# A change to a kernel

A Trainium2 kernel in raw Bass for eight cores. Each change is traced through the code before it is run; then its result is given, and at the end why.

## The inputs

From the reference program:

~~~python
kernel_name = 'mk_seq_preln_d1_jaxref_1024_330d30'
def setup_inputs(seed: int = 0):
    np.random.seed(seed)
    _w = jnp.asarray
    def _L0_attn_setup():
        import jax, jax.numpy as jnp
        import numpy as np
        KEY_DIM = 64
        key = jax.random.key(seed)
        ks = jax.random.split(key, 5)
        B, N, D, H, K, V = (2, 2048, 1024, 16, 64, 64)
        scale = 0.02
        return {'x': jax.random.normal(ks[0], (B, N, D), dtype=jnp.float32), 'query_proj': jax.random.normal(ks[1], (H, K, D), dtype=jnp.float32) * scale, 'key_proj': jax.random.normal(ks[2], (D, K), dtype=jnp.float32) * scale, 'value_proj': jax.random.normal(ks[3], (D, V), dtype=jnp.float32) * scale, 'output_proj': jax.random.normal(ks[4], (D, H, V), dtype=jnp.float32) * scale}
    _L0_attn_in = _L0_attn_setup()
    def _L0_ffn_setup():
        import jax, jax.numpy as jnp
        import numpy as np
        D_MODEL = 1024
        M = 64
        INNER = 16
        key = jax.random.key(seed)
        ks = jax.random.split(key, 9)
        def init(k, shape, fan_in):
            bound = 1.0 / np.sqrt(fan_in)
            return jax.random.uniform(k, shape, jnp.float32, -bound, bound)
        x = jax.random.normal(ks[0], (16, 4096, D_MODEL), dtype=jnp.float32)
        Win = init(ks[1], (D_MODEL, M), D_MODEL)
        bin_ = init(ks[2], (M,), D_MODEL)
        W1 = init(ks[3], (M, INNER), 1)
        b1 = init(ks[4], (M, INNER), 1)
        W2 = init(ks[5], (M, INNER), INNER)
        b2 = init(ks[6], (M,), INNER)
        Wout = init(ks[7], (M, D_MODEL), M)
        bout = init(ks[8], (D_MODEL,), M)
        return {'x': x, 'Win': Win, 'bin_': bin_, 'W1': W1, 'b1': b1, 'W2': W2, 'b2': b2, 'Wout': Wout, 'bout': bout}
    _L0_ffn_in = _L0_ffn_setup()
    _d = {
        "L0_attn_x": _L0_attn_in["x"],
        "L0_attn_query_proj": _L0_attn_in["query_proj"],
        "L0_attn_key_proj": _L0_attn_in["key_proj"],
        "L0_attn_value_proj": _L0_attn_in["value_proj"],
        "L0_attn_output_proj": _L0_attn_in["output_proj"],
        "L0_ffn_Win": _L0_ffn_in["Win"],
        "L0_ffn_bin_": _L0_ffn_in["bin_"],
        "L0_ffn_W1": _L0_ffn_in["W1"],
        "L0_ffn_b1": _L0_ffn_in["b1"],
        "L0_ffn_W2": _L0_ffn_in["W2"],
        "L0_ffn_b2": _L0_ffn_in["b2"],
        "L0_ffn_Wout": _L0_ffn_in["Wout"],
        "L0_ffn_bout": _L0_ffn_in["bout"],
    }
    _x0 = _d["L0_attn_x"]
    _d["L0_attn_x"] = jax.random.normal(jax.random.fold_in(jax.random.key(seed), 1), (4, 4096, 1024), dtype=_x0.dtype)
    del _x0
    return _d
~~~

## The kernel

This version passes the check below. Parts that the changes do not touch are left out, as marked.

~~~python
import contextlib
import numpy as np
import ml_dtypes
import concourse.bass as bass
import concourse.mybir as mybir
from concourse.bass_utils import run_bass_kernel_spmd
from concourse.alu_op_type import AluOpType as ALU
F32 = mybir.dt.float32
BF16 = mybir.dt.bfloat16
AF = mybir.ActivationFunctionType
D = 1024
DCH = 8
NOWN = 2048
NFULL = 4096
NHP = 8
NK = 4
NTW = 512
NTILES = 32
NSLAB = 8
OTILES = 16
EPS = 1e-5
NPT = 8
SEGS = [(0, hp, 4 * sl, 4 * sl + 4) for sl in range(2) for hp in range(4)]
SEGS += [(0, hp, 0, 8) for hp in range(4, NHP)]
SEGS += [(0, hp, 4 * sl, 4 * sl + 4) for sl in range(2, NSLAB) for hp in range(NHP)]
SEGS += [(k, hp, 0, 32) for k in range(1, NK) for hp in range(NHP)]
SEG_AT = [0]
for _k, _hp, _a, _b in SEGS:
    SEG_AT.append(SEG_AT[-1] + _b - _a)
NG = SEG_AT[-1]
SEG_OF = [s for s in range(len(SEGS)) for _ in range(SEG_AT[s + 1] - SEG_AT[s])]
LAST = NK - 1
GROUPS = [[4 * b + t for t in range(4)] for b in range(LAST)] + [[12, 13], [14, 15]]
GROUP_OF = {t: gi for gi, ts in enumerate(GROUPS) for t in ts}
def last_part(s):
    return SEGS[s][3] == 32
def queries_of(s):
    k, i, a, b = SEGS[s]
    return [("Q", k, c) for c in ([i] if k < LAST else [2 * (i % 4), 2 * (i % 4) + 1])]
def pv_at(s, r):
    d = 1 if SEGS[s][0] == 0 else 2
    if r < d:
        return []
    if r < 3 * d:
        return list(range(3 * (r - d), 3 * (r - d) + 3))
    return [2 * r, 2 * r + 1]
def phase_a_order():
    def q(k, *chunks):
        return [("Q", k, c) for c in chunks]
    o = [("V", 0, 0)] + q(0, 1, 2, 3) + [("K", 1, 0), ("V", 1, 0)] + q(0, 4, 5, 6, 7)
    for s in range(2, NSLAB):
        o += [("K", s, 0), ("V", s, 0)]
    return o + q(1, *range(NHP))
def output_parts(b):
    op = [[("op", 4 * b + t, h) for h in range(2)] for t in range(4)]
    fo = [("fo", 4 * b + t, h) for t in range(4) for h in range(2)]
    return op + [[], [("s2", b, 0)], fo[0:4], fo[4:8]]
# ... lines 58 to 74 left out
USES = phase_a_order() + later_order()
USE_NO = {u: n for n, u in enumerate(USES)}
def slab_buf(s):
    return s if s < 4 else 4 if s % 2 == 0 else 0
def heads_moved(n):
    k = 8 * LAST
    return 16 * (n // 2 + 1) if n < k else 16 * (k // 2) + 32 * ((n - k) // 2 + 1)
AHEAD = [4, 4, 4, 3, 2, 0]
AHEAD_1 = [4, 4, 2, 1, 0, 0]
class Dry:
    def wait_ge(self, *a, **k):
        return self
    then_inc = matmul = transpose = tensor_copy = tensor_scalar = tensor_tensor = wait_ge
    scalar_tensor_tensor = bn_stats = bn_aggr = wait_ge
SLOT = 92
SCORES = 22
SWITCH = 20
HALF = 12
PIECE = 22
PE_LAG = 25
DVE_LAG = 40
TR_LAG = 6
def pace(pe_side, dve_side):
# ... lines 98 to 100 left out
    def note(name, value, later=0):
        at[name, value] = now[0] + later
        if name in ("trd", "otd"):
            moves.append((name, value - 1))
    def ok(need, lag):
        return all(v <= 0 or at.get((name, v), 1 << 30) <= now[0] - lag for name, v in need)
# ... lines 107 to 109 left out
    def run(which, gen, where):
        counts[where][now[0]] = counts[where].get(now[0], 0) + 1
        head[which] = next(gen, None)
    def force(want, where):
        n = 0
        while not ok(want, -TR_LAG):
            mm = [("smd", v) for name, v in want if name == "sev"]
            if not ok(mm, 0) and ok(head["pe"], -TR_LAG):
                run("pe", pe, "pe" + where)
                n += 1
            else:
                assert head["dve"] is not None and ok(head["dve"][0], -TR_LAG), (now, head)
                run("dve", dve, "dve" + where)
        return n
    pe_lag = dve_lag = 0
    for g in range(-2, NG + 1):
        now[0] = g
        forced = 0
        if g + 2 < NG:
            s = SEG_OF[g + 2]
            mc = SEGS[s][2] + g + 2 - SEG_AT[s]
            want = [("sev", USE_NO.get(q, -1) + 1) for q in queries_of(s)]
            want.append(("sev", USE_NO.get(("K", mc // 4, 0), -1) + 1))
            if g == -2:
                want.append(("sev", USE_NO["V", 0, 0] + 1))
# ... lines 135 to 141 left out
        if g < 0 or g >= NG:
            continue
        s = SEG_OF[g]
        halves = pv_at(s, g - SEG_AT[s])
        forced += force([("sev", USE_NO["V", (SEGS[s][2] + h // 2) // 4, 0] + 1) for h in halves], "_v")
        pe_lag = min(pe_lag + PIECE * forced, PE_LAG)
        t = SCORES + HALF * len(halves) + (SWITCH if halves or forced else 0)
        switch = 0 if halves or forced else SWITCH
        while head["pe"] is not None and ok(head["pe"], 1):
            if pe_lag + t + switch + PIECE - SLOT > PE_LAG:
                break
            run("pe", pe, "pe")
            t += switch + PIECE
            switch = 0
        pe_lag = max(0, pe_lag + t - SLOT)
        room = SLOT + (0 if g + 1 in SEG_AT else DVE_LAG)
        while head["dve"] is not None and ok(head["dve"][0], 1) and dve_lag + head["dve"][1] <= room:
            dve_lag += head["dve"][1]
            run("dve", dve, "dve")
        dve_lag = max(0, dve_lag - SLOT)
    return counts, moves
def build_nc():
    nc = bass.Bass("TRN2", target_bir_lowering=False)
    x_own = nc.dram_tensor("x_own", [NOWN, D], F32, kind="ExternalInput").ap()
    x_oth = nc.dram_tensor("x_oth", [NOWN, D], F32, kind="ExternalInput").ap()
    wq_d = nc.dram_tensor("wq", [NHP, 128, DCH * 128], F32, kind="ExternalInput").ap()
    wk_d = nc.dram_tensor("wk", [128, DCH * 64], F32, kind="ExternalInput").ap()
    wv_d = nc.dram_tensor("wv", [128, DCH * 64], F32, kind="ExternalInput").ap()
    wp_d = nc.dram_tensor("wp", [128, DCH * D], F32, kind="ExternalInput").ap()
    win_d = nc.dram_tensor("win2", [128, DCH * 128], F32, kind="ExternalInput").ap()
    wout_d = nc.dram_tensor("wout2", [128, D], F32, kind="ExternalInput").ap()
    w1p_d = nc.dram_tensor("w1p", [128, 8], F32, kind="ExternalInput").ap()
    b1p_d = nc.dram_tensor("b1p", [128, 8], F32, kind="ExternalInput").ap()
    w2p_d = nc.dram_tensor("w2p", [128, 8], F32, kind="ExternalInput").ap()
    bin2_d = nc.dram_tensor("bin2", [128, 1], F32, kind="ExternalInput").ap()
    b2h_d = nc.dram_tensor("b2h", [128, 1], F32, kind="ExternalInput").ap()
    bout_d = nc.dram_tensor("boutbc", [128, D], F32, kind="ExternalInput").ap()
    ident_d = nc.dram_tensor("ident", [128, 128], BF16, kind="ExternalInput").ap()
    out_d = nc.dram_tensor("out", [NOWN, D], F32, kind="ExternalOutput").ap()
    xo_r = x_own.rearrange("(t p) d -> t p d", p=128)
    xt_r = x_oth.rearrange("(t p) d -> t p d", p=128)
    out_r = out_d.rearrange("(t p) d -> t p d", p=128)
    def xtile(i):
        return xo_r[i] if i < OTILES else xt_r[i - OTILES]
    st = contextlib.ExitStack()
    with st:
        def sbuf(name, shape, dt):
            return st.enter_context(nc.sbuf_tensor(name, shape, dt))
        def psum(name, shape):
            return st.enter_context(nc.psum_tensor(name, shape, F32))
        def sem(name):
            return st.enter_context(nc.semaphore("sem_" + name))
        wqb = sbuf("wqb", [128, NHP, DCH, 128], BF16)
        xtra = sbuf("xtra", [128, 4, D], F32)
        wpb = xtra[:, :, :].rearrange("p t d -> p (t d)").bitcast(BF16).rearrange("p (c d) -> p c d", d=D)
        wkb = sbuf("wkb", [128, DCH, 128], BF16)
        wvb = sbuf("wvb", [128, DCH, 64], BF16)
        winb = sbuf("winb", [128, DCH, 128], BF16)
        woutb = sbuf("woutb", [128, D], BF16)
        identb = sbuf("identb", [128, 128], BF16)
        boutbc = sbuf("boutbc_s", [128, D], F32)
        ones1 = sbuf("ones1", [1, 128], F32)
        w1p = sbuf("w1p_s", [128, 8], F32)
        b1p = sbuf("b1p_s", [128, 8], F32)
        b1adj = sbuf("b1adj", [128, 8], F32)
        w2p = sbuf("w2p_s", [128, 8], F32)
        bin2 = sbuf("bin2_s", [128, 1], F32)
        b2h = sbuf("b2h_s", [128, 1], F32)
        mhalf = sbuf("mhalf", [128, 1], F32)
        lnst = sbuf("lnst", [128, 4, 12], F32)
        lnmv = sbuf("lnmv", [128, 4, 2], F32)
        lnve = sbuf("lnve", [128, 4, 1], F32)
        rstd = sbuf("rstd", [128, 4, 1], F32)
        k2t = sbuf("k2t", [128, NFULL], BF16)
        vab = sbuf("vab", [128, 32, 65], BF16)
        r1t = sbuf("r1t", [128, 5, DCH, NTW], BF16)
        qt = sbuf("qt", [128, 2, NHP, NTW], BF16)
        ot = sbuf("ot", [128, 2, NHP, NTW], BF16)
        ptu = sbuf("ptu", [128, NPT, 1024], BF16)
        xbuf = sbuf("xbuf", [128, 4, D], F32)
        r1u = sbuf("r1u", [128, 4, D], BF16)
        oacc = sbuf("oacc", [128, NHP, 2, 260], F32)
        zrec = sbuf("zrec", [128, 2, 2, 4, 1], F32)
# ... lines 225 to 231 left out
        warm = sbuf("warm", [128, 1], F32)
        r2t = r1t[:, 4]
        sps = [psum("spa", [128, 1024]), psum("spb", [128, 1024])]
        obk = psum("ob", [128, 1024])
# ... lines 236 to 238 left out
        small = sem("small_loads")
        xl = [sem(f"xload{q}") for q in range(4)]
        xol = [sem(f"xload_pool{q}") for q in range(4)]
        xtl = [sem(f"xtra_load{q}") for q in range(4)]
        wkl, wvl, wpl, winl, woutl = (sem(n + "_load") for n in ("wk", "wv", "wp", "win", "wout"))
        wql = [sem(f"wq_load{c}") for c in range(NHP)]
        boutl = sem("bout_load")
# ... lines 246 to 248 left out
        veps = sem("var_eps")
        rsd = sem("rstd_set")
        bad = sem("bout_added")
        b1s = sem("b1adj_set")
        bns = sem("bn_stats")
        agg = sem("ln_aggr")
        nrm = sem("normed")
        sev = sem("side_evac")
        oev = sem("o_evac")
# ... lines 258 to 277 left out
        wkd = sem("wk_doubled")
        ptr = sem("first_transposed")
        pta = sem("first_transposes_moved_act")
        ptv = sem("first_transposes_moved_dve")
        kmm = sem("first_k_mm")
        kev = sem("first_k_evac")
        qmm = sem("first_q_mm")
        qev = sem("first_q_evac")
        pvd = sem("pv_mm")
        trl = [sem(f"tile_transposed{q}") for q in range(4)]
        otl = [sem(f"heads_transposed{q}") for q in range(2)]
        def wait_x(e, li):
            if 4 <= li < 8:
                e.wait_ge(xtl[li - 4], 16)
            elif li >= NTILES + 4:
                e.wait_ge(xol[li % 4], 16 * ((li - NTILES) // 4))
            else:
                e.wait_ge(xl[li % 4], 16 * (li // 4 + (li < 4)))
        def xt(li):
            return xtra[:, li - 4, :] if 4 <= li < 8 else xbuf[:, li % 4, :]
        def wait_ev(e, n):
            if n >= 0:
                e.wait_ge(sev, n + 1)
        kbank = [sps[1][:, 512:640], obk[:, 0:128]]
        qbank = [obk[:, 512 + 128 * i:640 + 128 * i] for i in range(3)] + [sps[1][:, 0:128]]
        def pe_side(te, note):
            for n, (kind, a, b) in enumerate(USES):
                bank = side[n % 2]
                free = ("sev", n - 1)
                if kind == "K":
                    yield [free, ("trd", 4 * a + 4)]
                    wait_ev(te, n - 2)
                    for q in range(4):
                        te.wait_ge(trl[q], 16 * a)
                    for j in range(DCH):
                        if j:
                            yield []
                        r = te.matmul(bank[:], wkb[:, j, :], r1t[:, slab_buf(a), j, :],
                                      start=(j == 0), stop=(j == DCH - 1))
                elif kind == "V":
                    yield [free]
                    if a == 0:
                        te.wait_ge(wvl, 16)
                    wait_ev(te, n - 2)
                    for sl in range(4):
                        if sl:
                            yield []
                        for j in range(DCH):
                            r = te.matmul(bank[:, sl * 64:(sl + 1) * 64],
                                          r1t[:, slab_buf(a), j, sl * 128:(sl + 1) * 128],
                                          wvb[:, j, :], start=(j == 0), stop=(j == DCH - 1))
                elif kind == "Q":
                    yield [free, ("onr", 8 * (a - 2) + b + 1 if a >= 2 else 0)]
                    if a == 0:
                        te.wait_ge(wql[b], 16)
                    wait_ev(te, n - 2)
                    for j in range(DCH):
                        if j:
                            yield []
                        r = te.matmul(bank[:], wqb[:, b, j, :], r1t[:, a, j, :],
                                      start=(j == 0), stop=(j == DCH - 1))
                elif kind == "ot":
                    yield [free, ("onr", 8 * a + b + 1)]
                    wait_ev(te, n - 2)
                    te.wait_ge(onr, 8 * a + b + 1)
                    view = bank[:, :].bitcast(BF16)
                    for c in range(4):
                        r = te.transpose(view[:, c * 128:(c + 1) * 128], on[:, b % 2, c, :], identb[:])
                elif kind in ("op", "oq"):
                    blk, t = a // 4, a % 4
                    heads = NHP if kind == "op" else NHP - 2
                    done = 8 * blk + ({12: 3, 14: 6}[a // 2 * 2] if blk == LAST else NHP - 1)
                    yield [free, ("otd", done + 1)]
                    if a == 0 and b == 0:
                        te.wait_ge(wpl, 16)
                    wait_ev(te, n - 2)
                    te.wait_ge(otl[done % 2], heads_moved(done))
                    te.wait_ge(otl[1 - done % 2], heads_moved(done - 1))
                    for c in range(heads):
                        if c:
                            yield []
                        r = te.matmul(bank[:], ot[:, blk % 2, c, t * 128:(t + 1) * 128],
                                      wpb[:, c, b * 512:(b + 1) * 512],
                                      start=(c == 0), stop=(c == heads - 1))
                elif kind == "s2":
                    li = NTILES + GROUPS[a][-1]
                    yield [free, ("trd", li + 1)]
                    if a == 0:
                        te.wait_ge(winl, 16)
                    wait_ev(te, n - 2)
                    for t in GROUPS[a]:
                        te.wait_ge(trl[t % 4], 16 * ((NTILES + t) // 4))
                    for j in range(DCH):
                        if j:
                            yield []
                        w = 128 * len(GROUPS[a])
                        r = te.matmul(bank[:, 0:w], winb[:, j, :], r2t[:, j, 0:w],
                                      start=(j == 0), stop=(j == DCH - 1))
                else:
                    gi, t = GROUP_OF[a], a % 4
                    yield [free, ("g2c", gi + 1)]
                    if a == 0 and b == 0:
                        te.wait_ge(woutl, 16)
                    wait_ev(te, n - 2)
                    te.wait_ge(g2c, gi + 1)
                    r = te.matmul(bank[:], g2b[:, t * 128:(t + 1) * 128],
                                  woutb[:, b * 512:(b + 1) * 512], start=True, stop=True)
                r.then_inc(smd, 1)
                note("smd", n + 1)
        def pv_half(te, s, h):
            k, hp, a, b = SEGS[s]
            n = SEG_AT[s + 1] - SEG_AT[s]
            i, hd = h // 2, h % 2
            g = SEG_AT[s] + i
            for c in range(4):
                r = te.matmul(osum[:, hd, c * 65:(c + 1) * 65],
                              ptu[:, g % NPT, hd * 512 + c * 128:hd * 512 + (c + 1) * 128],
                              vab[:, a + i, :], start=(i == 0 and c == 0), stop=(i == n - 1),
                              skip_group_check=True)
            if h == 2 * n - 1:
                r.then_inc(pvd, 1)
        def ln_stats_a(v, li):
            q = li % 4
            wait_x(v, li)
            v.bn_stats(lnst[:, q, 0:6], xt(li)[:, 0:512])
        def ln_stats_b(v, li):
            q = li % 4
            v.bn_stats(lnst[:, q, 6:12], xt(li)[:, 512:1024]).then_inc(bns, 1)
            v.wait_ge(bns, li + 1)
            v.bn_aggr(lnmv[:, q, :], lnst[:, q, :]).then_inc(agg, 1)
        def ln_stats(v, li):
            ln_stats_a(v, li)
            ln_stats_b(v, li)
        def ln_norm(v, li):
            q = li % 4
            v.wait_ge(rsd, li + 1)
            if 4 <= li < 8:
                v.wait_ge(ptr, li - 3)
            elif li >= 8:
                v.wait_ge(trl[q], 16 * (li // 4 - 1))
            v.tensor_scalar(r1u[:, q, :], xt(li), lnmv[:, q, 0:1], rstd[:, q, :],
                            op0=ALU.subtract, op1=ALU.mult).then_inc(nrm, 1)
        def dve_side(v, note):
            stats = norms = 4
            late = []
            for n, (kind, a, b) in enumerate(USES):
                ahead = [4 * u[1] + (AHEAD[d] if u[1] > 1 else AHEAD_1[d])
                         for d, u in enumerate(USES[n:n + 6]) if u[0] == "K"]
                while ahead and norms < max(ahead):
                    if stats <= min(norms + 1, NTILES - 1):
                        yield [], 70
                        ln_stats_a(v, stats)
                        yield [], 90
                        ln_stats_b(v, stats)
                        stats += 1
                        note("agg", stats)
                    else:
                        yield [("agg", norms + 1)], 82
                        ln_norm(v, norms)
                        norms += 1
                        note("trd", norms, TR_LAG)
                bank = side[n % 2]
                yield [("smd", n + 1)], 42 if kind in ("V", "ot") else 70
                v.wait_ge(smd, n + 1)
                if kind == "K":
                    v.tensor_copy(k2t[:, a * 512:(a + 1) * 512], bank[:]).then_inc(sev, 1)
                elif kind == "V":
                    v.tensor_copy(vab[:, 4 * a:4 * a + 4, 0:64],
                                  bank[:, 0:256].rearrange("p (m d) -> p m d", d=64)).then_inc(sev, 1)
                elif kind == "Q":
                    v.tensor_copy(qt[:, a % 2, b, :], bank[:]).then_inc(sev, 1)
                elif kind == "ot":
                    i, q0 = b % 4, 256 * (b // 4)
                    v.tensor_copy(ot[:, a % 2, 2 * i:2 * i + 2, q0:q0 + 256],
                                  bank[:, :].bitcast(BF16)[:, 0:512].rearrange("p (c t) -> p c t", c=2)
                                  ).then_inc(sev, 1)
                elif kind in ("op", "oq"):
                    t = a % 4
                    if b == 0:
                        wait_x(v, NTILES + a)
                    xh = xbuf[:, t, b * 512:(b + 1) * 512]
                    v.tensor_tensor(xh, xh, bank[:], op=ALU.add).then_inc(sev, 1)
                elif kind == "s2":
                    w = 128 * len(GROUPS[a])
                    v.tensor_copy(s2sb[:, 0:w], bank[:, 0:w]).then_inc(sev, 1)
                else:
                    t = a % 4
                    xh = xbuf[:, t, b * 512:(b + 1) * 512]
                    v.tensor_tensor(xh, xh, bank[:], op=ALU.add).then_inc(sev, 1)
                    note("sev", n + 1)
                    yield [], 70
                    v.wait_ge(sev, n + 1)
                    if a == 0 and b == 0:
                        v.wait_ge(boutl, 16)
                    v.tensor_tensor(xh, xh, boutbc[:, b * 512:(b + 1) * 512], op=ALU.add).then_inc(bad, 1)
# ... lines 473 to 492 left out
                if kind == "s2":
                    f = 16 * a
                    v.wait_ge(sev, n + 1)
                    for p in range(8):
# ... lines 497 to 499 left out
                        v.tensor_scalar(z, s2sb[:, 0:w], w1p[:, p:p + 1], b1adj[:, p:p + 1],
                                        op0=ALU.mult, op1=ALU.add).then_inc(ffn, 1)
                        yield [], 60
                        v.wait_ge(ffn, f + 2 * p + 1)
                        v.tensor_scalar(hh, z, 0.0, w2p[:, p:p + 1], op0=ALU.max,
                                        op1=ALU.mult).then_inc(ffn, 1)
                        if p:
                            yield [], 75
# ... lines 508 to 519 left out
        def run(gen, n):
            for _ in range(n):
                next(gen, None)
        block = st.enter_context(nc.Block())
        @block.tensor
        def _(te):
# ... lines 526 to 528 left out
            for step in range(5):
                if step < 4:
                    te.wait_ge(nrm, step + 1)
                    if step >= 2:
                        te.wait_ge(pta, step - 1)
                    view = side[step % 2][:, :].bitcast(BF16)
                    for j in range(DCH):
                        r = te.transpose(view[:, j * 128:(j + 1) * 128],
                                         r1u[:, step, j * 128:(j + 1) * 128], identb[:])
                    r.then_inc(ptr, 1)
                i = step - 1
                if i < 0:
# ... lines 541 to 560 left out
            for g in range(-2, NG):
# ... lines 562 to 565 left out
                if g + 2 < NG:
# ... lines 567 to 569 left out
                    if r == 0 and s > 0:
                        wait_ev(te, max(USE_NO.get(q, -1) for q in queries_of(s)))
                    if s == 0:
                        te.wait_ge(kev, min(r + 2, 4))
                    elif k == 0 and hp == 0 and (a + r) % 4 == 0:
                        wait_ev(te, USE_NO["K", (a + r) // 4, 0])
# ... lines 576 to 588 left out
                else:
                    te.wait_ge(ex, g + 1)
                run(gen, counts["pe_v"].get(g, 0))
                if g >= 0:
                    s = SEG_OF[g]
                    k, hp, a, b = SEGS[s]
                    for h in pv_at(s, g - SEG_AT[s]):
                        if h == 0 and s > 0:
                            before = SEGS[s - 1]
                            if before[0] == 0:
                                te.wait_ge(oev, s)
                            else:
                                te.wait_ge(onr, 8 * before[0] + before[1] + 1)
                        if k == 0 and hp == 0 and h % 8 == 0:
                            wait_ev(te, USE_NO["V", (a + h // 2) // 4, 0])
                        pv_half(te, s, h)
                run(gen, counts["pe"].get(g, 0))
            run(gen, 1 << 20)
            wait_ev(te, USE_NO["ot", LAST, NHP - 1])
            for t in GROUPS[-1]:
                for h in range(2):
                    for c in (NHP - 2, NHP - 1):
                        r = te.matmul(sps[t % 2][:, h * 512:(h + 1) * 512],
                                      ot[:, LAST % 2, c, t % 4 * 128:(t % 4 + 1) * 128],
                                      wpb[:, c, h * 512:(h + 1) * 512], start=(c == NHP - 2),
                                      stop=(c == NHP - 1))
                r.then_inc(opt, 1)
            for n, t in enumerate(GROUPS[-1]):
                te.wait_ge(xad, n + 1)
                for h in range(2):
                    te.matmul(sps[t % 2][:, h * 512:(h + 1) * 512], ones1[:],
                              boutbc[0:1, h * 512:(h + 1) * 512], start=True, stop=False)
                te.wait_ge(nrm, NTILES + t + 1)
                view = side[n][:, :].bitcast(BF16)
                for j in range(DCH):
                    r = te.transpose(view[:, j * 128:(j + 1) * 128], r1u[:, t % 4, j * 128:(j + 1) * 128],
                                     identb[:])
                r.then_inc(rtt, 1)
            te.wait_ge(rta, 1)
            te.wait_ge(rtv, 1)
            for j in range(DCH):
                r = te.matmul(obk[:, 0:256], winb[:, j, :], r2t[:, j, 256:512],
                              start=(j == 0), stop=(j == DCH - 1))
            r.then_inc(s2t, 1)
            te.wait_ge(g2c, len(GROUPS))
# ... lines 634 to 638 left out
        def o_out(v, s):
# ... lines 640 to 646 left out
            if last_part(s):
# ... lines 648 to 656 left out
                r = v.tensor_tensor(on[:, n % 2].rearrange("p c (h e) -> p h c e", h=2),
                                    src[:, :, :, 0:64], zrec[:, n % 2].to_broadcast([128, 2, 4, 64]),
                                    op=ALU.mult)
                r.then_inc(onr, 1)
        @block.vector
        def _(v):
            ln_stats(v, 0)
            ln_stats(v, 1)
            ln_norm(v, 0)
            ln_norm(v, 1)
            ln_stats(v, 2)
            ln_norm(v, 2)
            ln_stats(v, 3)
            ln_norm(v, 3)
            v.wait_ge(ptr, 4)
            v.tensor_copy(r1t[:, 0, :, 384:512],
                          side[1][:, :].bitcast(BF16).rearrange("p (j t) -> p j t", t=128)).then_inc(ptv, 1)
            v.wait_ge(qmm, 1)
            v.tensor_copy(qt[:, 0, 0, 0:384], obk[:, 512:896]).then_inc(qev, 1)
            v.wait_ge(qmm, 2)
            v.tensor_copy(qt[:, 0, 0, 384:512], qbank[3]).then_inc(qev, 1)
            gen = dve_side(v, lambda *a: None)
            next(gen)
            for g in range(-2, NG + 1):
                run(gen, counts["dve_s"].get(g, 0))
                if g > 0 and g in SEG_AT:
                    o_out(v, SEG_AT.index(g) - 1)
                if g == SEG_AT[32]:
                    v.wait_ge(small, 16 * 5)
                    v.scalar_tensor_tensor(b1adj[:], w1p[:], bin2[:], b1p[:], op0=ALU.mult, op1=ALU.add)
                run(gen, counts["dve_v"].get(g, 0))
                run(gen, counts["dve"].get(g, 0))
            run(gen, 1 << 20)
            for n, t in enumerate(GROUPS[-1]):
                li = NTILES + t
                v.wait_ge(opt, n + 1)
                v.tensor_tensor(xbuf[:, t % 4, :], xbuf[:, t % 4, :], sps[t % 2][:], op=ALU.add).then_inc(xad, 1)
                v.wait_ge(xad, n + 1)
                ln_stats(v, li)
                ln_norm(v, li)
            v.wait_ge(rtt, 2)
            v.tensor_copy(r2t[:, :, 384:512], side[1][:, :].bitcast(BF16).rearrange("p (j t) -> p j t", t=128)
                          ).then_inc(rtv, 1)
            for p in range(8):
                v.wait_ge(rel, p + 1)
                dst = g2b[:, 256:512] if p == 7 else gacc[p % 2][:, 0:256]
                if p == 0:
                    v.tensor_scalar(dst, zt[p % 4], w2p[:, p:p + 1], b2h[:], op0=ALU.mult,
                                    op1=ALU.add).then_inc(gtl, 1)
                else:
                    v.wait_ge(gtl, p)
                    v.scalar_tensor_tensor(dst, zt[p % 4], w2p[:, p:p + 1], gacc[(p + 1) % 2][:, 0:256],
                                           op0=ALU.mult, op1=ALU.add).then_inc(g2c if p == 7 else gtl, 1)
            for t in GROUPS[-1]:
                for h in range(2):
                    v.wait_ge(fot, 2 * (t - GROUPS[-1][0]) + h + 1)
                    xh = xbuf[:, t % 4, h * 512:(h + 1) * 512]
                    v.tensor_tensor(xh, xh, sps[t % 2][:, h * 512:(h + 1) * 512], op=ALU.add).then_inc(oad, 1)
        @block.scalar
        def _(sc):
            sc.wait_ge(wset, 1)
            sc.activation(warm[:], warm[:], AF.Exp)
            sc.wait_ge(wkl, 16)
            sc.activation(wkb[:, :, 64:128], wkb[:, :, 0:64], AF.Copy).then_inc(wkd, 1)
            for step in range(5):
                if step < 3:
                    sc.wait_ge(ptr, step + 1)
                    sc.activation(r1t[:, 0, :, step * 128:(step + 1) * 128],
                                  side[step % 2][:, :].bitcast(BF16).rearrange("p (j t) -> p j t", t=128),
                                  AF.Copy).then_inc(pta, 1)
                i = step - 1
                if i >= 0:
                    sc.wait_ge(kmm, i + 1)
                    sc.activation(k2t[:, i * 128:(i + 1) * 128], kbank[i % 2], AF.Copy).then_inc(kev, 1)
            for g in range(NG):
                sc.wait_ge(smm, g + 1)
                sc.activation(ptu[:, g % NPT, :], sps[g % 2][:], AF.Exp, scale=0.125).then_inc(ex, 1)
            sc.wait_ge(rtt, 1)
            sc.activation(r2t[:, :, 256:384], side[0][:, :].bitcast(BF16).rearrange("p (j t) -> p j t", t=128),
                          AF.Copy).then_inc(rta, 1)
            sc.wait_ge(s2t, 1)
            for p in range(8):
                if p >= 4:
                    sc.wait_ge(gtl, p - 3)
                sc.activation(zt[p % 4], obk[:, 0:256], AF.Relu, bias=b1adj[:, p:p + 1],
                              scale=w1p[:, p:p + 1]).then_inc(rel, 1)
            for n, t in enumerate(GROUPS[-1]):
                sc.wait_ge(oad, 2 * n + 2)
                sc.dma_start(out_r[t][:, 512:1024], xbuf[:, t % 4, 512:1024]).then_inc(osa, 16)
            sc.wait_ge(osa, 32)
        def rstd_of(e, li):
            q = li % 4
            e.wait_ge(agg, li + 1)
            e.tensor_scalar(lnve[:, q, :], lnmv[:, q, 1:2], EPS, None, op0=ALU.add).then_inc(veps, 1)
            e.wait_ge(veps, li + 1)
            e.tensor_tensor(rstd[:, q, :], lnve[:, q, :], mhalf[:], op=ALU.pow).then_inc(rsd, 1)
        @block.gpsimd
        def _(e):
            e.dma_start(wkb[:, :, 0:64], wk_d.rearrange("p (j m) -> p j m", m=64)).then_inc(wkl, 16)
            e.dma_start(wqb[:, 0], wq_d[0].rearrange("p (j m) -> p j m", m=128)).then_inc(wql[0], 16)
            e.memset(warm[:], 0.0).then_inc(wset, 1)
            e.memset(mhalf[:], -0.5)
            e.memset(ones1[:], 1.0)
            e.memset(vab[:, :, 64:65], 1.0).then_inc(pset, 1)
            e.wait_ge(pset, 1)
            for i in range(NTILES):
                rstd_of(e, i)
                if i == 2:
                    e.dma_start(wvb[:], wv_d.rearrange("p (j m) -> p j m", m=64)).then_inc(wvl, 16)
                for c in {2: [1], 3: [2, 3], 5: [4], 6: [5], 7: [6], 8: [7]}.get(i, []):
                    e.dma_start(wqb[:, c], wq_d[c].rearrange("p (j m) -> p j m", m=128)).then_inc(wql[c], 16)
                if i == 20:
                    e.dma_start(winb[:], win_d.rearrange("p (j m) -> p j m", m=128)).then_inc(winl, 16)
                    e.dma_start(woutb[:], wout_d).then_inc(woutl, 16)
                    e.wait_ge(nrm, 8)
                    e.dma_start(wpb, wp_d.rearrange("p (c d) -> p c d", d=D)).then_inc(wpl, 16)
            for ts in GROUPS[:-1]:
                for t in ts:
                    rstd_of(e, NTILES + t)
                for t in ts:
                    e.wait_ge(bad, 2 * t + 2)
                    e.dma_start(out_r[t], xbuf[:, t % 4, :]).then_inc(ost[t % 4], 16)
                for t in ts:
                    if t + 4 < OTILES:
                        e.wait_ge(ost[t % 4], 16 * (t // 4 + 1))
                        e.dma_start(xbuf[:, t % 4, :], xo_r[t + 4]).then_inc(xol[t % 4], 16)
            for t in GROUPS[-1]:
                rstd_of(e, NTILES + t)
            for q in range(4):
                e.wait_ge(ost[q], 16 * (NK if q < 2 else NK - 1))
        def tile_transpose(e, li, dst):
            e.wait_ge(nrm, li + 1)
            e.dma_start_transpose(dst, r1u[:, li % 4, :]).then_inc(trl[li % 4], 16)
        def head_transpose(e, k, i):
            n = 8 * k + i
            if i == 0 and k >= 2:
                wait_ev(e, USE_NO["op", 4 * (k - 2) + 3, 1])
            e.wait_ge(onr, n + 1)
            if k < LAST:
                e.dma_start_transpose(ot[:, k % 2, i, :].rearrange("p (c t) -> p c t", c=4),
                                      on[:, n % 2].rearrange("p c t -> p (c t)")).then_inc(otl[n % 2], 16)
            else:
                q0 = 256 * (i // 4)
                for c in range(2):
                    e.dma_start_transpose(
                        ot[:, k % 2, 2 * (i % 4) + c, q0:q0 + 256].rearrange("p (c t) -> p c t", c=2),
                        on[:, n % 2, 2 * c:2 * c + 2].rearrange("p c t -> p (c t)")).then_inc(otl[n % 2], 16)
        @block.sync
        def _(e):
            e.dma_start(identb[:], ident_d).then_inc(idl, 16)
            for i in range(4):
                e.dma_start(xbuf[:, i, :], xtile(i)).then_inc(xl[i], 16)
            for i in range(4, 8):
                wait_x(e, i - 2)
                e.dma_start(xt(i), xtile(i)).then_inc(xtl[i - 4], 16)
            for i in range(8, 12):
                e.wait_ge(nrm, i - 7)
                e.dma_start(xt(i), xtile(i)).then_inc(xl[i % 4], 16)
            for kind, n in moves:
                if kind == "otd":
                    if n < 8 * NK - 1:
                        head_transpose(e, n // 8, n % 8)
                    continue
                if n >= NTILES:
                    t = n - NTILES
                    if t == GROUPS[GROUP_OF[t]][0]:
                        wait_ev(e, USE_NO["s2", GROUP_OF[t] - 1, 0] if t else USE_NO["V", 6, 0])
                    tile_transpose(e, n, r2t[:, :, t % 4 * 128:t % 4 * 128 + 128])
                    continue
                sl = n // 4
                if n >= 8:
                    e.wait_ge(nrm, n + 1)
                    src = xtile(n + 4) if n < NTILES - 4 else xo_r[n % 4]
                    e.dma_start(xbuf[:, n % 4, :], src).then_inc(xl[n % 4], 16)
                if sl in (5, 6, 7) and n % 4 == 0:
                    last = [i for i, u in enumerate(USES) if u[:2] == ("V", sl - 2) or sl == 5 and u[:2] == ("Q", 0)]
                    wait_ev(e, max(last))
                tile_transpose(e, n, r1t[:, slab_buf(sl), :, n % 4 * 128:n % 4 * 128 + 128])
                if n == 10:
                    e.dma_start(w1p[:], w1p_d).then_inc(small, 16)
                    e.dma_start(b1p[:], b1p_d).then_inc(small, 16)
                    e.dma_start(w2p[:], w2p_d).then_inc(small, 16)
                    e.dma_start(bin2[:], bin2_d).then_inc(small, 16)
                    e.dma_start(b2h[:], b2h_d).then_inc(small, 16)
                if n == 20:
                    e.dma_start(boutbc[:], bout_d).then_inc(boutl, 16)
            for n, t in enumerate(GROUPS[-1]):
                e.wait_ge(oad, 2 * n + 1)
                e.dma_start(out_r[t][:, 0:512], xbuf[:, t % 4, 0:512]).then_inc(osp, 16)
            e.wait_ge(osp, 32)
    return nc
_NC_CACHE = {}
def _get_nc():
    if "nc" not in _NC_CACHE:
        _NC_CACHE["nc"] = build_nc()
    return _NC_CACHE["nc"]
def host_prep(inputs):
# ... lines 854 to 867 left out
    def chunks(w):
        return np.ascontiguousarray(w.reshape(DCH, 128, -1).transpose(1, 0, 2).reshape(128, -1))
    wq = Wq.transpose(2, 0, 1).reshape(DCH, 128, NHP, 128)
    common = {
        "wq": np.ascontiguousarray(wq.transpose(2, 1, 0, 3).reshape(NHP, 128, D)),
# ... lines 873 to 893 left out
def kernel(**inputs):
    in_maps = host_prep(inputs)
    nc = _get_nc()
    res = run_bass_kernel_spmd(nc, in_maps, core_ids=list(range(8)))
    out = np.empty((4, 4096, 1024), np.float32)
    for c in range(8):
        b, h = c // 2, c % 2
        out[b, h * NOWN:(h + 1) * NOWN] = np.asarray(res.results[c]["out"])
    return out
~~~

## The check

Each version is built for the chip and then run in the instruction-level simulator with its race detector on. The run must end, and the outputs must be finite and agree with the reference within bounds. A version can fail by a data race, a semaphore race, a deadlock, NaN or inf, wrong values, a read of memory that it has not written, or a refusal by the build. The simulator fills memory that was never written with NaN and refuses most reads of bytes that still belong to an earlier tile.

## Change 1, to the kernel above

~~~diff
--- before.py
+++ after.py
@@ -20,6 +20,7 @@
 OTILES = 16
 EPS = 1e-5
 NPT = 8
+ON_ACT = (5, 7)
 SEGS = [(0, hp, 4 * sl, 4 * sl + 4) for sl in range(2) for hp in range(4)]
 SEGS += [(0, hp, 0, 8) for hp in range(4, NHP)]
 SEGS += [(0, hp, 4 * sl, 4 * sl + 4) for sl in range(2, NSLAB) for hp in range(NHP)]
@@ -148,7 +149,7 @@
         t = SCORES + HALF * len(halves) + (SWITCH if halves or forced else 0)
         switch = 0 if halves or forced else SWITCH
         while head["pe"] is not None and ok(head["pe"], 1):
-            if pe_lag + t + switch + PIECE - SLOT > PE_LAG:
+            if pe_lag + t + switch + PIECE - SLOT > (PE_LAG if g >= 14 else 75):
                 break
             run("pe", pe, "pe")
             t += switch + PIECE
@@ -208,6 +209,7 @@
         bin2 = sbuf("bin2_s", [128, 1], F32)
         b2h = sbuf("b2h_s", [128, 1], F32)
         mhalf = sbuf("mhalf", [128, 1], F32)
+        nbias = sbuf("nbias", [128, 4, 1], F32)
         lnst = sbuf("lnst", [128, 4, 12], F32)
         lnmv = sbuf("lnmv", [128, 4, 2], F32)
         lnve = sbuf("lnve", [128, 4, 1], F32)
@@ -284,6 +286,8 @@
         qmm = sem("first_q_mm")
         qev = sem("first_q_evac")
         pvd = sem("pv_mm")
+        nbs = sem("neg_mean_set")
+        nra = sem("normed_by_act")
         trl = [sem(f"tile_transposed{q}") for q in range(4)]
         otl = [sem(f"heads_transposed{q}") for q in range(2)]
         def wait_x(e, li):
@@ -295,6 +299,11 @@
                 e.wait_ge(xl[li % 4], 16 * (li // 4 + (li < 4)))
         def xt(li):
             return xtra[:, li - 4, :] if 4 <= li < 8 else xbuf[:, li % 4, :]
+        def wait_normed(e, li):
+            if li in ON_ACT:
+                e.wait_ge(nra, ON_ACT.index(li) + 1)
+            else:
+                e.wait_ge(nrm, li + 1 - sum(i < li for i in ON_ACT))
         def wait_ev(e, n):
             if n >= 0:
                 e.wait_ge(sev, n + 1)
@@ -305,15 +314,18 @@
                 bank = side[n % 2]
                 free = ("sev", n - 1)
                 if kind == "K":
-                    yield [free, ("trd", 4 * a + 4)]
+                    parts = [(0, 3), (3, 4)] if a == 1 else [(0, 4)]
+                    yield [free, ("trd", 4 * a + parts[0][1])]
                     wait_ev(te, n - 2)
-                    for q in range(4):
-                        te.wait_ge(trl[q], 16 * a)
-                    for j in range(DCH):
-                        if j:
-                            yield []
-                        r = te.matmul(bank[:], wkb[:, j, :], r1t[:, slab_buf(a), j, :],
-                                      start=(j == 0), stop=(j == DCH - 1))
+                    for t0, t1 in parts:
+                        for q in range(t0, t1):
+                            te.wait_ge(trl[q], 16 * a)
+                        cols = slice(128 * t0, 128 * t1)
+                        for j in range(DCH):
+                            if j % (4 if t1 - t0 == 1 else 1) == 0 and t0 + j:
+                                yield [("trd", 4 * a + t1)] if j == 0 else []
+                            r = te.matmul(bank[:, cols], wkb[:, j, :], r1t[:, slab_buf(a), j, cols],
+                                          start=(j == 0), stop=(j == DCH - 1))
                 elif kind == "V":
                     yield [free]
                     if a == 0:
@@ -349,7 +361,7 @@
                     done = 8 * blk + ({12: 3, 14: 6}[a // 2 * 2] if blk == LAST else NHP - 1)
                     yield [free, ("otd", done + 1)]
                     if a == 0 and b == 0:
-                        te.wait_ge(wpl, 16)
+                        te.wait_ge(wpl, 16 * DCH)
                     wait_ev(te, n - 2)
                     te.wait_ge(otl[done % 2], heads_moved(done))
                     te.wait_ge(otl[1 - done % 2], heads_moved(done - 1))
@@ -424,7 +436,7 @@
                 ahead = [4 * u[1] + (AHEAD[d] if u[1] > 1 else AHEAD_1[d])
                          for d, u in enumerate(USES[n:n + 6]) if u[0] == "K"]
                 while ahead and norms < max(ahead):
-                    if stats <= min(norms + 1, NTILES - 1):
+                    if stats <= min(norms + 1, max(ahead) - 1):
                         yield [], 70
                         ln_stats_a(v, stats)
                         yield [], 90
@@ -432,8 +444,9 @@
                         stats += 1
                         note("agg", stats)
                     else:
-                        yield [("agg", norms + 1)], 82
-                        ln_norm(v, norms)
+                        if norms not in ON_ACT:
+                            yield [("agg", norms + 1)], 82
+                            ln_norm(v, norms)
                         norms += 1
                         note("trd", norms, TR_LAG)
                 bank = side[n % 2]
@@ -618,7 +631,7 @@
                 for h in range(2):
                     te.matmul(sps[t % 2][:, h * 512:(h + 1) * 512], ones1[:],
                               boutbc[0:1, h * 512:(h + 1) * 512], start=True, stop=False)
-                te.wait_ge(nrm, NTILES + t + 1)
+                wait_normed(te, NTILES + t)
                 view = side[n][:, :].bitcast(BF16)
                 for j in range(DCH):
                     r = te.transpose(view[:, j * 128:(j + 1) * 128], r1u[:, t % 4, j * 128:(j + 1) * 128],
@@ -729,6 +742,13 @@
                     sc.wait_ge(kmm, i + 1)
                     sc.activation(k2t[:, i * 128:(i + 1) * 128], kbank[i % 2], AF.Copy).then_inc(kev, 1)
             for g in range(NG):
+                if g in (6, 11):
+                    i = (6, 11).index(g)
+                    li = ON_ACT[i]
+                    sc.wait_ge(nbs, i + 1)
+                    sc.wait_ge(ptr, li - 3)
+                    sc.activation(r1u[:, li % 4, :], xt(li), AF.Identity, bias=nbias[:, li % 4, :],
+                                  scale=rstd[:, li % 4, :]).then_inc(nra, 1)
                 sc.wait_ge(smm, g + 1)
                 sc.activation(ptu[:, g % NPT, :], sps[g % 2][:], AF.Exp, scale=0.125).then_inc(ex, 1)
             sc.wait_ge(rtt, 1)
@@ -750,6 +770,10 @@
             e.tensor_scalar(lnve[:, q, :], lnmv[:, q, 1:2], EPS, None, op0=ALU.add).then_inc(veps, 1)
             e.wait_ge(veps, li + 1)
             e.tensor_tensor(rstd[:, q, :], lnve[:, q, :], mhalf[:], op=ALU.pow).then_inc(rsd, 1)
+            if li in ON_ACT:
+                e.wait_ge(rsd, li + 1)
+                e.tensor_scalar(nbias[:, q, :], lnmv[:, q, 0:1], rstd[:, q, :], -1.0, op0=ALU.mult,
+                                op1=ALU.mult).then_inc(nbs, 1)
         @block.gpsimd
         def _(e):
             e.dma_start(wkb[:, :, 0:64], wk_d.rearrange("p (j m) -> p j m", m=64)).then_inc(wkl, 16)
@@ -763,13 +787,17 @@
                 rstd_of(e, i)
                 if i == 2:
                     e.dma_start(wvb[:], wv_d.rearrange("p (j m) -> p j m", m=64)).then_inc(wvl, 16)
-                for c in {2: [1], 3: [2, 3], 5: [4], 6: [5], 7: [6], 8: [7]}.get(i, []):
+                for c in {2: [1], 3: [2], 4: [3], 8: [4], 9: [5], 10: [6], 11: [7]}.get(i, []):
                     e.dma_start(wqb[:, c], wq_d[c].rearrange("p (j m) -> p j m", m=128)).then_inc(wql[c], 16)
                 if i == 20:
                     e.dma_start(winb[:], win_d.rearrange("p (j m) -> p j m", m=128)).then_inc(winl, 16)
                     e.dma_start(woutb[:], wout_d).then_inc(woutl, 16)
-                    e.wait_ge(nrm, 8)
-                    e.dma_start(wpb, wp_d.rearrange("p (c d) -> p c d", d=D)).then_inc(wpl, 16)
+                if i >= 24:
+                    c = i - 24
+                    if c == 0:
+                        e.wait_ge(nra, 2)
+                    wait_normed(e, 6)
+                    e.dma_start(wpb[:, c, :], wp_d[:, c * D:(c + 1) * D]).then_inc(wpl, 16)
             for ts in GROUPS[:-1]:
                 for t in ts:
                     rstd_of(e, NTILES + t)
@@ -785,7 +813,7 @@
             for q in range(4):
                 e.wait_ge(ost[q], 16 * (NK if q < 2 else NK - 1))
         def tile_transpose(e, li, dst):
-            e.wait_ge(nrm, li + 1)
+            wait_normed(e, li)
             e.dma_start_transpose(dst, r1u[:, li % 4, :]).then_inc(trl[li % 4], 16)
         def head_transpose(e, k, i):
             n = 8 * k + i
@@ -809,9 +837,6 @@
             for i in range(4, 8):
                 wait_x(e, i - 2)
                 e.dma_start(xt(i), xtile(i)).then_inc(xtl[i - 4], 16)
-            for i in range(8, 12):
-                e.wait_ge(nrm, i - 7)
-                e.dma_start(xt(i), xtile(i)).then_inc(xl[i % 4], 16)
             for kind, n in moves:
                 if kind == "otd":
                     if n < 8 * NK - 1:
@@ -825,13 +850,15 @@
                     continue
                 sl = n // 4
                 if n >= 8:
-                    e.wait_ge(nrm, n + 1)
+                    wait_normed(e, n)
                     src = xtile(n + 4) if n < NTILES - 4 else xo_r[n % 4]
                     e.dma_start(xbuf[:, n % 4, :], src).then_inc(xl[n % 4], 16)
                 if sl in (5, 6, 7) and n % 4 == 0:
                     last = [i for i, u in enumerate(USES) if u[:2] == ("V", sl - 2) or sl == 5 and u[:2] == ("Q", 0)]
                     wait_ev(e, max(last))
                 tile_transpose(e, n, r1t[:, slab_buf(sl), :, n % 4 * 128:n % 4 * 128 + 128])
+                if n < 8:
+                    e.dma_start(xt(n + 4), xtile(n + 4)).then_inc(xl[n % 4], 16)
                 if n == 10:
                     e.dma_start(w1p[:], w1p_d).then_inc(small, 16)
                     e.dma_start(b1p[:], b1p_d).then_inc(small, 16)
~~~

### Trace

1. The hunks, in order.
 - `ON_ACT = (5, 7)` is new: tiles 5 and 7 are normalised on ScalarE.
 - `pace`: the limit is 75 instead of `PE_LAG` while g < 14.
 - `nbias` [128,4,1] F32 and semaphores `nbs`, `nra` are new, as is the helper `wait_normed`.
 - K use: for slab 1 the matmuls run in two column parts, 0:384 and 384:512.
 - `wpl` is waited for at 16*8 instead of 16.
 - `dve_side`: stats are capped at `max(ahead) - 1`, and norms of 5 and 7 are skipped.
 - PE tail: the `nrm` wait becomes `wait_normed`.
 - ScalarE: two Identity activations, before exp 6 and exp 11.
 - Pool: `nbias` computation, wq loads moved later, `wpb` load split into 8 chunks at i = 24..31.
 - Sync: loads of tiles 8..11 move to after the transposes of tiles 4..7; `nrm` waits become `wait_normed`.

2. Counts of `nrm`. DVE now increments for 0,1,2,3,4,6,8,... `wait_normed(6)` asks 7-1 = 6, and tile 6 is the sixth. Tile 8 asks 9-2 = 7, the seventh. Tile 32 asks 31, matching 30 earlier increments plus its own. Tiles 5 and 7 ask `nra` 1 and 2. The PE prologue's `nrm` step+1, steps 0..3, is unaffected. The old `e.wait_ge(nrm, 8)` is gone. No other printed wait uses a raw `nrm` count beyond 4.

3. The ScalarE operands. The activation gives rstd*x + nbias. Pool writes nbias as mean * rstd * -1, so the result is (x-mean)*rstd, as on DVE. Pool waits `rsd` li+1 before reading rstd and has waited `agg` for lnmv. ScalarE waits `nbs`, which follows both. Bias and scale are [128,1] pointer operands in SBUF, which the engine takes. `xt(5)` is in xtra; ScalarE does not wait `xtl[1]` itself, but DVE's stats did, and bns, agg, rsd, nbs carry that order.

4. Output r1u[:,1] and r1u[:,3]. Previous readers are the PE transposes of tiles 1 and 3: `sc.wait_ge(ptr, li - 3)` gives 2 and 4. The next DVE writers, norms 9 and 11, wait `trl[q]` >= 16, the transposes of 5 and 7, which themselves waited on `nra`. Both directions are ordered.

5. Does rstd slot 1 get overwritten before ScalarE reads it? DVE no longer reads tile 5's rstd, so DVE order no longer protects it. Pool's `rstd_of(9)` waits `agg` 10. DVE's stats 9 waits `xl[1]` >= 32. That load is issued by sync at move 5, after `wait_normed(5)`, meaning `nra` >= 1. So rstd[1] and lnmv[1] are rewritten only after the activation. For slot 3, tile 11's load follows `nra` >= 2. The moved load is one thing that closes it.

6. xbuf loads. At move 4 sync has waited `nrm` >= 5, so norms 0..3 are finished and xbuf[0..3] are all free; moves 5, 6, 7 come later in the same stream. Loads 8..11 raise `xl` from 16 to 32; `wait_x(8)` asks 16*2. Tile 12's load at move 8 comes after tile 8 was normalised, hence after load 8 arrived. No two loads on one `xl` are in flight together.

7. DVE stream, by hand. n=0 V0: ahead 4, nothing. n=1 Q1: ahead 5, stats 4, norm 4. n=2 Q2: ahead 6, stats 5, norm 5 skipped, `trd` 6 noted. n=3 Q3: ahead 8, stats 6, stats 7, norm 6, `trd` 7 and 8 noted together. n=4 K1, n=5 V1: no stats. n=6 Q4: K2 at d=4, ahead 10, stats 8, 9, norms 8, 9. The cap never starves a norm: at norms = max-1, stats max-1 is still allowed. With max 32 it equals the old cap. Stats 9, which needs `nra` 1, comes after K1's evacuation.

8. Could K1 on PE stand before the scores that ScalarE needs? The activation for tile 7 follows exp 10, so scores 10 must precede K1's last part: PE iteration 8 or later. The first part needs tile 5, so scores 5, iteration 3 or later. The `pace` model knows nothing of ScalarE, so this rests on its placement.
 With limit 75: g=0 gives 5 pieces of Q1 (t 22 to 152, lag 60), g=1 one more, and g=2 forces the remaining two because scores 4 need Q1. Q2 has 2 pieces at g=2, 2 at g=3, 2 at g=4, 1 at g=5, and the last is forced at g=6. Stats 6 thus comes no earlier than about g=6, and norm 6, after 320 units of stats, about g=9 or 10; Q3 is forced at g=10 and norm 6 precedes its evacuation. Some cost bookkeeping at the unseen lines of `pace` can shift this slightly. `note("trd", norms, TR_LAG)` adds 6, and the voluntary loop wants one more. Even a norm at g=6 gives 13, above 8. Before g=14 no want names K1, since `mc // 4` is 0. K1 is forced at g=14, where scores 15 are already issued. No cycle.

9. Does that force satisfy its assertion? At g=14 K1 needs `trd` 7 then 8 at most g+6 = 20; norm 6 by g=10 gives 16. `free` is sev 3, Q2, evacuated at g=6. Satisfied.

10. Can ScalarE stop at g=6 or 11? It needs agg 6 and agg 8. Stats 5 lies in DVE before Q2's evacuation (DVE iteration at most 6), stats 7 before Q3's (at most 10). The o_out calls in front of them are those at g=4 and g=8, which need exps 0..7 at most. Neither depends on the exp being held.

11. K1 in two accumulation groups in one bank. The first closes with stop at j=7 over columns 0:384; the second starts on 384:512. `first_mm` clears bits, not data, over the bank, as the Trainium skill's PSUM page states, and the first group adds nothing afterwards. The columns are disjoint. `smd` rises on the last matmul only. Part 1 waits trl 0,1,2, part 2 waits trl 3; `cols` matches both bank and r1t. For a != 1 one part (0,4) reproduces the old code.

12. Moved wq loads. wq 3 is issued after `rstd_of(4)`, which needs stats 4, before Q1's evacuation. wq 4 follows stats 8 and wq 5 stats 9, both in DVE before Q4's evacuation; wq 6 follows stats 10, before Q5's; wq 7 follows stats 11, before Q6's. None needs the matmul that waits for it.

13. wpb over xtra. Pool waits `nra` 2 and `nrm` 6, covering readers 4, 5, 6, 7. Eight chunks of D columns add 8*16 = 128, and PE asks exactly the full total, so partial completions cannot meet it. The cast stays on the Pool queue. rstd 31 comes before any op use's need, as every K slab precedes later_order's uses.

14. Sync's order: move 20 waits for V3; before V3's evacuation `max(ahead)` is 24, stats up to 23, whose load is from move 19. Space grows by one small tensor of 16 bytes a partition, perhaps padded.

15. Forecast. No fault was found. The riskiest new access is ScalarE's read of rstd[:,1] and rstd[:,3] against Pool's rewrite, closed by `e.dma_start(xt(n + 4), xtile(n + 4))` standing after `wait_normed`. The remaining risk is an unseen `nrm` wait or bookkeeping in `pace`. The version should pass.

Verdict before the run: it passes the check (chance of passing: 87 in 100).

### Result

The version passed the check. It also gave the right result on a Trainium2 chip.

## Why change 1 passed

A near version deadlocked:

~~~text
DeadlockException: Deadlock detected!
simulate(): machine quiescent with 5 timeline(s) still parked — deadlock:
  Core 0: PE is stuck at I-12748 (EventSemaphore, just before kernel.py:637): sem_normed (Sem140) is 46 and must be >= 47. Everything found on this core that adds to it has run; DVE I-13940 (TensorScalarPtr, kernel.py:430) is the last in program order.
  Core 0: PL is stuck at I-16610 (EventSemaphore): barrier_Pool_Activation_PE_DVE_SP_gather (Sem96) is 0 and must be >= 4. ACT I-16601 (Drain, just after kernel.py:765) would add 1, but comes 21 instructions after I-16048, where ACT is stuck; 3 more instructions would add to it.
[cut]
~~~

From that version to this one:

~~~diff
--- before.py
+++ after.py
@@ -150,5 +150,5 @@
         switch = 0 if halves or forced else SWITCH
         while head["pe"] is not None and ok(head["pe"], 1):
-            if pe_lag + t + switch + PIECE - SLOT > PE_LAG:
+            if pe_lag + t + switch + PIECE - SLOT > (PE_LAG if g >= 14 else 75):
                 break
             run("pe", pe, "pe")
@@ -632,5 +632,5 @@
                     te.matmul(sps[t % 2][:, h * 512:(h + 1) * 512], ones1[:],
                               boutbc[0:1, h * 512:(h + 1) * 512], start=True, stop=False)
-                te.wait_ge(nrm, NTILES + t + 1)
+                wait_normed(te, NTILES + t)
                 view = side[n][:, :].bitcast(BF16)
                 for j in range(DCH):
~~~

ON_ACT moves tiles 5 and 7 to ScalarE, where they add to `nra`, not `nrm`. DVE normalises 48 tiles less those two, so `nrm` ends at 46. Every wait on `nrm` for a tile after 7 must therefore ask two less. The easiest one to miss is in the PE tail, away from the changed prologue.

`wait_normed(te, NTILES + t)` keeps it right: for t = 14 it asks 47 - 2 = 45, for t = 15 it asks 46. The near version kept `te.wait_ge(nrm, NTILES + t + 1)`, which asks 47 at t = 14. Its message shows exactly that: `sem_normed` is 46, must be >= 47, and everything that adds to it has run. The deciding rule, that a wait above the total of all increments never passes, comes from the code's count and is confirmed by the message. The other waits in the cut message, such as the Pool barrier at 0, likely follow from the stuck PE.

The order of the new ScalarE work also holds. Loads of tiles 9 and 11 stand after the sync queue has waited for tiles 5 and 7, so DVE cannot rewrite `lnmv`, and Pool cannot rewrite `rstd`, in slots 1 and 3 before the activations have run.

The trace in hindsight. The forecast was right. Step 2 decided it: it counted `nrm` without tiles 5 and 7, checked `wait_normed` at tiles 6, 8 and 32, and found no raw `nrm` wait left above 4. It did not work tiles 46 and 47, which ask 45 and 46 of a final 46; the near version broke there. Step 15 named the `rstd` rewrite as riskiest; step 5 closes that. Step 8 miscounts the pieces: it carries the lag of 60 into g=1, but the printed `pe_lag = min(pe_lag + PIECE * forced, PE_LAG)` cuts it to 25 there. By the printed lines g=1 then takes two pieces of Q1, not one, and Q2's matmuls end about g=4, so the g=6 that steps 8 and 9 give for Q2 is late. The conclusion stands, since step 8's own fallback (a norm at g=6 gives 13, above 8) does not need that count. Steps 8 and 9 lean on `pace`, partly left out, and step 13 on `later_order`, left out. The result settles those doubts for this schedule, in the simulator and in the chip run.

To carry over. When some producers of a counting semaphore are moved to another engine with its own semaphore, recount the final total and check every absolute wait against it, the last ones in the kernel's tail included.
